# A change to a kernel

A Trainium2 kernel in raw Bass. Each change is traced through the code before it is run; then its result is given, and at the end why.

## The inputs

From the reference program:

~~~python
kernel_name = 'mk_adj_seq_d2_adj_r2_020cd6'
~~~

The reference program's inputs, by name, type and shape:

~~~text
x: float32 [64, 128, 256]
adj: int32 [64, 128, 128]
L0_gnn_ln1_g: float32 [256]
L0_gnn_ln1_b: float32 [256]
L0_gnn_ln2_g: float32 [256]
L0_gnn_ln2_b: float32 [256]
L0_gnn_wq: float32 [256, 256]
L0_gnn_bq: float32 [256]
L0_gnn_wk: float32 [256, 256]
L0_gnn_bk: float32 [256]
L0_gnn_wv: float32 [256, 256]
L0_gnn_bv: float32 [256]
L0_gnn_wo: float32 [256, 256]
L0_gnn_bo: float32 [256]
L0_gnn_w1: float32 [256, 1024]
L0_gnn_b1: float32 [1024]
L0_gnn_w2: float32 [1024, 256]
L0_gnn_b2: float32 [256]
L1_gnn_Wq: float32 [256, 256]
L1_gnn_bq: float32 [256]
L1_gnn_Wk: float32 [256, 256]
L1_gnn_bk: float32 [256]
L1_gnn_Wv: float32 [256, 256]
L1_gnn_bv: float32 [256]
L1_gnn_gamma: float32 [256]
L1_gnn_beta: float32 [256]
~~~

## The kernel

This version passes the check below. Parts that the changes do not touch are left out, as marked.

~~~python
import concourse.bass as bass
from concourse import mybir
from contextlib import ExitStack
F32 = mybir.dt.float32
F32R = mybir.dt.float32r
I32 = mybir.dt.int32
ALU = mybir.AluOpType
ACT = mybir.ActivationFunctionType
B, N, F = 64, 128, 256
H = 8
D = F // H
FF = 4 * F
G = 4
GROUPS = B // G
KH = F // 128
MC = FF // 128
GN = G * N
GF = G * F
PAIR = 2
ROUNDS = 4
SLOTS = 2 * ROUNDS
HOPS = 4
ALPHA = 0.1
# ... lines 24 to 27 left out
QSCALE = 1.0 / float(D) ** 0.5
# ... lines 29 to 35 left out
def graph_transformer(nc, x, adj, vec_cols, vec_rows, wq, wk, wv, wo, w1, w2, hwq, hwk, hwv, out):
# ... lines 37 to 39 left out
    def sb(stack, name, shape, dt=F32):
        return stack.enter_context(nc.sbuf_tensor(name, shape, dt))
    def sem(name):
        return outer.enter_context(nc.semaphore(name))
# ... lines 44 to 48 left out
    with outer:
        bank = [outer.enter_context(nc.psum_tensor(f"bank{i}", [128, 512], F32)) for i in range(8)]
        acts = sb(outer, "acts", [128, GROUPS * GF])
# ... lines 52 to 64 left out
        xn = sb(outer, "xn", [128, G, F])
        xnT = tuple(sb(outer, f"xnT_{p}", [128, KH, GN], F32R) for p in ("hi", "lo"))
        def split_weight(stack, name, shape):
            return tuple(sb(stack, f"{name}_{part}", shape, F32R) for part in ("hi", "lo"))
        wq_s = split_weight(outer, "wq", [128, KH, F])
        wk_s = split_weight(outer, "wk", [128, KH, F])
        wv_s = split_weight(outer, "wv", [128, KH, F])
# ... lines 72 to 91 left out
        m_t_ready = sem("m_t_ready")
        m_hi_ready = sem("m_hi_ready")
        m_lo_ready = sem("m_lo_ready")
        up_ready = sem("up_ready")
        down_done = sem("down_done")
# ... lines 97 to 103 stand in the diff
        tr = bank[4:6]
        def mlp_norm_stats(dve, g):
            for j in range(G):
                last = nc.vector.bn_stats(stats[:, j, :], acts[:, bass.ds(g * GF + j * F, F)])
# ... lines 108 to 126 left out
        def mlp_transpose(pe, g):
            pe.wait_ge(m_normed, g + 1)
            for half in range(KH):
# ... lines 130 to 132 left out
                last.then_inc(m_t_ready, 1)
# ... lines 134 to 139 left out
        def mlp_add_down(dve, g):
            dve.wait_ge(b2_added, g + 1)
            dve.wait_ge(down_done, g * MC + MC)
            for i in range(2):
                where = acts[:, bass.ds(g * GF + i * PAIR * F, PAIR * F)]
                nc.vector.tensor_tensor(where, bank[6 + i][:, :], where, ALU.add).then_inc(x2_added, 1)
        def mlp_split_high(act, g):
            for half in range(KH):
                act.wait_ge(m_t_ready, g * 2 + half + 1)
                nc.scalar.activation(xnT[0][:, half, :], tr[half][:, :], ACT.Copy).then_inc(m_hi_ready, 1)
        def split_low(dve, g, hi_ready, lo_ready):
            for half in range(KH):
# ... lines 152 to 157 stand in the diff
                    last = nc.tensor.transpose(lin[half][:, j * N:(j + 1) * N],
                                               xn[:, j, half * 128:(half + 1) * 128], ident[:, :])
                last.then_inc(proj_ready, 1)
            def feature_major(which, half):
# ... lines 162 to 165 left out
                last.then_inc(proj_ready, 1)
            def node_major(which, pair):
# ... lines 168 to 174 left out
                last.then_inc(proj_ready, 1)
# ... lines 176 to 187 left out
        def attention_phase():
            s = ExitStack()
            with s:
# ... lines 191 to 194 left out
                qT = [sb(s, f"qT{i}", [128, KH, GN]) for i in range(2)]
# ... lines 196 to 204 left out
                score_bank, pt_bank, lin = bank[0:2], bank[2:4], bank[4:6]
# ... lines 206 to 235 left out
                resid_ready = sem("resid_ready")
# ... lines 237 to 241 left out
                proj_ready = sem("proj_ready")
# ... lines 243 to 250 left out
                pt_copied = sem("pt_copied")
# ... lines 252 to 272 left out
                cur_units_at = {6: (0, 1), 7: (2, 3)}
                prev_units_at = {1: (4,), 2: (5,), 3: (6, 7)}
# ... lines 275 to 277 left out
                def _(sp):
                    def load(g, par):
                        sp.dma_start(xin[par][:, :, :], x[g, :, :, :]).then_inc(x_loaded[par], 16)
                        sp.dma_start(adj_sb[par][:, :, :], adj[g, :, :, :]).then_inc(adj_loaded[par], 16)
# ... lines 282 to 292 left out
                def _(pool):
# ... lines 294 to 300 left out
                    def root(g):
                        wait_apart(pool, moments_ready, g + 1, pool_waits)
                        nc.gpsimd.tensor_scalar(var_eps[:, :], moments[:, :, 1], EPS, None, ALU.add)\
                            .then_inc(var_ready, 1)
                        pool.wait_ge(var_ready, g + 1)
                        nc.gpsimd.tensor_tensor(rstd[:, :], var_eps[:, :], neg_half[:, :], ALU.pow)\
                            .then_inc(rstd_ready, 1)
                    def mask(g, par, early, step):
# ... lines 309 to 330 left out
                    def normalise_round(g, slot):
                        pair, r = slot // ROUNDS, slot % ROUNDS
                        pool.wait_ge(shares_ready, g * SLOTS + slot + 1)
                        part = probs[pair][:, :, r:H:4, :]
# ... lines 335 to 385 left out
                    def transpose_probs(g, unit, early):
                        graph, half = unit // 2, unit % 2
                        pair = graph // PAIR
                        if unit % 4 == 0:
                            pe.wait_ge(normalised, g * SLOTS + ROUNDS * pair + ROUNDS)
                        if not early:
                            pe.wait_ge(pt_copied, g * SLOTS + unit - 1)
                        for c in range(4):
                            last = nc.tensor.transpose(pt_bank[unit % 2][:, c * N:(c + 1) * N],
                                                       probs[pair][:, graph % PAIR, 4 * half + c, :], ident[:, :])
                        last.then_inc(pt_ready, 1)
# ... lines 397 to 504 left out
                def _(act):
# ... lines 506 to 513 left out
                    def project(g, par, chunk, early):
# ... lines 515 to 518 left out
                        elif chunk < 4:
# ... lines 520 to 522 left out
                            nc.scalar.activation(qT[par][:, h, :], lin[h][:, :], ACT.Identity,
                                                 scale=-QSCALE, bias=q_bias[:, h:h + 1])\
# ... lines 525 to 542 left out
                    def copy_probs(g, unit, early):
                        act.wait_ge(pt_ready, g * SLOTS + unit + 1)
                        if not early:
                            act.wait_ge(pv_ready, g * SLOTS + unit - 1)
                        nc.scalar.activation(probsT[unit % 2][:, :], pt_bank[unit % 2][:, :], ACT.Copy)\
                            .then_inc(pt_copied, 1)
# ... lines 549 to 573 left out
                def _(dve):
# ... lines 575 to 592 left out
                    def mask_round(g, par, slot, early):
# ... lines 594 to 673 left out
                    def fold_biases():
# ... lines 675 to 677 left out
                        nc.vector.tensor_tensor(q_bias[:, :], fold_bank[:, fold_at["wq"]:fold_at["wq"] + KH],
                                                cols[:, COLS["bq"]], ALU.add).then_inc(col_biases_ready, 1)
                        nc.vector.tensor_tensor(cv[:, :], fold_bank[:, fold_at["wv"]:fold_at["wv"] + KH],
                                                cols[:, COLS["bv"]], ALU.add).then_inc(cv_ready, 1)
# ... lines 682 to 703 left out
                    def group(g, par, cur, prev, nxt):
                        for slot in range(SLOTS):
# ... lines 706 to 722 left out
                            if cur and not nxt and slot == 1:
                                dve.wait_ge(proj_ready, GROUPS * 8 - 6)
# ... lines 725 to 739 left out
                            if cur and not prev and slot == 3:
                                dve.wait_ge(fold_ready, 1)
                                nc.vector.tensor_tensor(b1_folded[:, :], wo_bank[:, 0:MC], cols[:, COLS["b1"]],
                                                        ALU.add).then_inc(b1_ready, 1)
                    run(dve, group)
        def mlp_phase():
            s = ExitStack()
            with s:
# ... lines 748 to 772 left out
                def _(pool):
                    def group(g, prev, nxt):
                        pool.wait_ge(m_normed, g + 1)
                        where = group_acts(g).rearrange("p (j f) -> p j f", j=G)
                        nc.gpsimd.tensor_tensor(where, where, row("b2").unsqueeze(1).broadcast_to([128, G, F]),
                                                ALU.add).then_inc(b2_added, 1)
                        if nxt:
                            mlp_root(pool, g + 1)
# ... lines 781 to 787 stand in the diff
                        if not early:
                            pe.wait_ge(gelu_done, g * MC + m - RING + 1)
                        mlp_up(g, m)
                    def down_chunk(g, m, early):
                        pe.wait_ge(hid_split, g * MC + m + 1)
                        if m == 0 and not early:
                            pe.wait_ge(x2_added, g * 2)
# ... lines 795 to 802 left out
                    def group(g, prev, nxt):
# ... lines 804 to 807 left out
                                down_chunk(g, m - 2, early=not prev)
# ... lines 809 to 815 stand in the diff
                            down_chunk(g, m, early=False)
                    run(pe, group)
                @block.scalar
                def _(act):
                    def group(g, prev, nxt):
# ... lines 821 to 828 left out
                        else:
                            for half in range(KH):
                                act.wait_ge(h_proj_ready, half + 1)
# ... lines 832 to 835 left out
                def _(dve):
# ... lines 837 to 845 left out
                    def group(g, prev, nxt):
                        for m in range(MC):
# ... lines 848 to 853 left out
                                mlp_norm_stats(dve, g + 1)
# ... lines 855 to 864 stand in the diff
                            split_low(dve, 0, h_hi_ready, h_lo_ready)
                    def refill_weight(i):
                        hi, lo = (wq_s, wk_s, wv_s)[i]
# ... lines 868 to 873 left out
        def hop_phase():
            s = ExitStack()
            with s:
# ... lines 877 to 883 stand in the diff
                z0 = [sb(s, f"z0{i}", [128, G, F]) for i in range(2)]
                z0_part = [sb(s, f"z0_part{i}", [128, G, F]) for i in range(2)]
                resid = [sb(s, f"resid{i}", [128, G, F]) for i in range(2)]
                probs = [sb(s, f"h_probs{i}", [128, PAIR, H, N]) for i in range(2)]
                least = [sb(s, f"h_least{i}", [128, PAIR * H]) for i in range(2)]
# ... lines 889 to 896 stand in the diff
                dve_waits = sem("h_dve_waits")
# ... lines 898 to 902 left out
                resid_ready = sem("h_resid_ready")
                proj_ready, hi_ready, lo_ready = h_proj_ready, h_hi_ready, h_lo_ready
# ... lines 905 to 907 left out
                round_kept = sem("round_kept")
                round_masked = sem("h_round_masked")
                exp_done = sem("h_exp_done")
                pt_ready = sem("h_pt_ready")
# ... lines 912 to 934 stand in the diff
                    return g * 8 + (8 if par else 16)
                def run(engine, group, drain):
                    group(0, 0, cur=True, prev=False, nxt=True, tail=False)
                    group(1, 1, cur=True, prev=True, nxt=True, tail=False)
                    for i in range(1, GROUPS // 2 - 1):
                        group(i * 2, 0, cur=True, prev=True, nxt=True, tail=True)
                        group(i * 2 + 1, 1, cur=True, prev=True, nxt=True, tail=True)
                    group(GROUPS - 2, 0, cur=True, prev=True, nxt=True, tail=True)
# ... lines 943 to 952 stand in the diff
                    def load(g, par):
                        sp.dma_start(adj_sb[par][:, :, :], adj[g, :, :, :]).then_inc(adj_loaded[par], 16)
                    def store(g, pair):
                        sp.wait_ge(y_ready, g * 2 + pair + 1)
                        sp.dma_start(out[g, :, PAIR * pair:PAIR * (pair + 1), :], y[pair][:, :, :])\
                            .then_inc(y_free[pair], 16)
                    load(0, 0)
# ... lines 960 to 976 stand in the diff
                def _(pool):
                    def mask(g, par, early):
                        if not early:
                            pool.wait_ge(round_masked, (g - 1) * SLOTS)
                        wait_apart(pool, adj_loaded[par], loaded(g, par), pool_waits)
                        nc.gpsimd.tensor_scalar(fill[par][:, :, :], adj_sb[par][:, :, :], 0.0, HOP_MASK,
                                                ALU.is_equal, ALU.mult).then_inc(fill_ready, 1)
                        wait_apart(pool, fill_ready, g + 1, pool_waits)
                        nc.gpsimd.tensor_scalar(keep[par][:, :, :], fill[par][:, :, :], -1.0 / HOP_MASK, 1.0,
# ... lines 986 to 999 stand in the diff
                        pair, r = slot // ROUNDS, slot % ROUNDS
                        pool.wait_ge(shares_ready, n + 1)
                        part = probs[pair][:, :, r:H:4, :]
                        nc.gpsimd.tensor_tensor(
                            part, part, shares[slot % 2][:, :, :].unsqueeze(3)
                            .broadcast_to([128, PAIR, KH, N]), ALU.mult).then_inc(normalised, 1)
                    def root(n):
                        wait_apart(pool, moments_ready, n + 1, pool_waits)
                        nc.gpsimd.tensor_scalar(var_eps[:, 0:PAIR], moments[:, 0:PAIR, 1], EPS, None, ALU.add)\
                            .then_inc(var_ready, 1)
                        pool.wait_ge(var_ready, n + 1)
                        nc.gpsimd.tensor_tensor(rstd[:, 0:PAIR], var_eps[:, 0:PAIR], neg_half[:, 0:PAIR], ALU.pow)\
                            .then_inc(rstd_ready, 1)
                    mask(0, 0, early=True)
                    def group(g, par, cur, prev, nxt, tail):
                        for slot in range(SLOTS):
                            if prev and slot == 0:
# ... lines 1017 to 1044 stand in the diff
                        elif chunk == 1:
                            if not first:
# ... lines 1047 to 1057 left out
                    def scores(g, par, slot, early):
                        if slot == 0:
                            pe.wait_ge(proj_copied, g * 4 + 4)
                        if not early:
                            pe.wait_ge(round_kept, g * SLOTS + slot)
                        score_rounds(score_bank, qT[par], kT[par], slot // ROUNDS, slot % ROUNDS)\
                            .then_inc(scores_ready, 1)
                    def transpose_probs(g, unit, early):
                        graph, half = unit // 2, unit % 2
                        pair = graph // PAIR
                        if unit % 4 == 0:
                            pe.wait_ge(normalised, g * SLOTS + ROUNDS * pair + ROUNDS)
                        if not early:
                            pe.wait_ge(pt_copied, g * SLOTS + unit - 1)
                        for c in range(4):
                            last = nc.tensor.transpose(pt_bank[unit % 2][:, c * N:(c + 1) * N],
                                                       probs[pair][:, graph % PAIR, 4 * half + c, :], ident[:, :])
                        last.then_inc(pt_ready, 1)
                    def forward_products(to, z_, pair):
# ... lines 1077 to 1086 left out
                    def back_transposes(to, zT_):
                        for j in range(PAIR):
                            for half in range(KH):
                                transpose = nc.tensor.transpose(
# ... lines 1091 to 1127 stand in the diff
                                    project(g + 1, 1 - par, chunk)
# ... lines 1129 to 1171 stand in the diff
                    def project(g, par, chunk, early):
                        act.wait_ge(proj_ready, g * 8 + chunk + 1)
                        if chunk < 2:
                            nc.scalar.activation(xsT[0][:, chunk, :], lin[chunk][:, :], ACT.Copy)\
# ... lines 1176 to 1187 left out
                    def exponentials(g, slot, early):
# ... lines 1189 to 1192 left out
                        for j in range(PAIR):
                            for half in range(KH):
                                h = r + 4 * half
                                last = nc.scalar.activation(
                                    probs[pair][:, j, h, :], probs[pair][:, j, h, :], ACT.Exp, scale=-1.0,
                                    bias=least[pair][:, j * H + h:j * H + h + 1],
                                    accum_out=sums[slot % 2][:, j, half:half + 1])
                        last.then_inc(exp_done, 1)
                    def copy_probs(g, unit, early):
# ... lines 1202 to 1259 stand in the diff
                    def values(g, par, p, early):
                        dve.wait_ge(proj_ready, g * 8 + 7 + p)
# ... lines 1262 to 1268 left out
                    def keep_round(g, par, slot, early):
# ... lines 1270 to 1275 left out
                        nc.vector.tensor_tensor(
# ... lines 1277 to 1279 left out
                            .broadcast_to([128, PAIR, KH, N]), ALU.mult).then_inc(round_kept, 1)
                    def mask_round(g, par, slot):
                        pair, r = slot // ROUNDS, slot % ROUNDS
                        wait_apart(dve, round_kept, g * SLOTS + slot + 1, dve_waits)
# ... lines 1284 to 1291 left out
                    def invert_sums(g, slot, early):
                        n = g * SLOTS + slot
                        if not early:
                            dve.wait_ge(normalised, n - 1)
# ... lines 1296 to 1320 stand in the diff
                        wait_apart(dve, stats_ready, n + 1, dve_waits)
                        for j in range(PAIR):
                            last = nc.vector.bn_aggr(moments[:, j, :], stats[:, j, :])
                        last.then_inc(moments_ready, 1)
                    def final_centre(g, pair):
                        n = g * 2 + pair
                        dve.wait_ge(rstd_ready, n + 1)
                        for j in range(PAIR):
                            last = nc.vector.scalar_tensor_tensor(
                                out=y[pair][:, j, :], in0=y[pair][:, j, :], scalar=moments[:, j, 0:1],
                                in1=row("gamma"), op0=ALU.subtract, op1=ALU.mult)
                        last.then_inc(centred, 1)
                    def final_scale(g, pair):
                        n = g * 2 + pair
                        dve.wait_ge(centred, n + 1)
                        for j in range(PAIR):
                            last = nc.vector.scalar_tensor_tensor(
                                out=y[pair][:, j, :], in0=y[pair][:, j, :], scalar=rstd[:, j:j + 1],
                                in1=row("beta"), op0=ALU.mult, op1=ALU.add)
                        last.then_inc(y_ready, 1)
# ... lines 1341 to 1413 stand in the diff
            with att_stack:
# ... lines 1415 to 1449 left out
~~~

## The check

Each version is built for the chip and then run in the instruction-level simulator with its race detector on. The run must end, and the outputs must be finite and agree with the reference within bounds. A version can fail by a data race, a semaphore race, a deadlock, NaN or inf, wrong values, a read of memory that it has not written, or a refusal by the build. The simulator fills memory that was never written with NaN and refuses most reads of bytes that still belong to an earlier tile.

## Change 1, to the kernel above

~~~diff
--- before.py
+++ after.py
@@ -97,7 +97,6 @@
         b2_added = sem("b2_added")
         x2_added = sem("x2_added")
         RING = 4
-        xs_ready = sem("xs_ready")
         h_proj_ready = sem("h_proj_ready")
         h_hi_ready = sem("xsT_hi_ready")
         h_lo_ready = sem("xsT_lo_ready")
@@ -152,6 +151,8 @@
                 dve.wait_ge(hi_ready, g * 2 + half + 1)
                 nc.vector.tensor_tensor(xnT[1][:, half, :], tr[half][:, :], f32(xnT[0][:, half, :]),
                                         ALU.subtract).then_inc(lo_ready, 1)
+        def group_x(g):
+            return acts[:, g * GF:(g + 1) * GF].rearrange("p (j f) -> p j f", j=G)
         def pe_project(pe, lin, xn, act_s, weights, proj_ready):
             def transpose(half):
                 for j in range(G):
@@ -781,7 +782,7 @@
                     run(pool, group)
                 @block.tensor
                 def _(pe):
-                    hop_transpose = pe_project(pe, tr, xn, xnT, None, h_proj_ready)[0]
+                    hop_transpose = pe_project(pe, tr, group_x(0), xnT, None, h_proj_ready)[0]
                     def up_chunk(g, m, early):
                         if m == 0:
                             pe.wait_ge(m_lo_ready, g * 2 + 2)
@@ -809,7 +810,7 @@
                         if nxt:
                             mlp_transpose(pe, g + 1)
                         else:
-                            pe.wait_ge(xs_ready, 1)
+                            pe.wait_ge(x2_added, 2)
                             for half in range(KH):
                                 hop_transpose(half)
                         for m in (MC - 2, MC - 1):
@@ -855,10 +856,6 @@
                             if nxt and m == 4:
                                 dve.wait_ge(m_t_ready, g * 2 + 2)
                                 mlp_normalise(dve, g + 1)
-                            if not nxt and m == 4:
-                                dve.wait_ge(m_t_ready, GROUPS * 2)
-                                nc.vector.tensor_copy(xn[:, :, :].rearrange("p j f -> p (j f)"), acts[:, 0:GF])\
-                                    .then_inc(xs_ready, 1)
                         if nxt:
                             split_low(dve, g + 1, m_hi_ready, m_lo_ready)
                         else:
@@ -877,7 +874,6 @@
                 adj_sb = [sb(s, f"h_adj_sb{i}", [128, G, N], I32) for i in range(2)]
                 keep = [sb(s, f"keep{i}", [128, G, N]) for i in range(2)]
                 fill = [sb(s, f"fill{i}", [128, G, N]) for i in range(2)]
-                xs = [xn, sb(s, "xs1", [128, G, F])]
                 xsT = xnT
                 qT = [sb(s, f"h_qT{i}", [128, KH, GN]) for i in range(2)]
                 kT = [sb(s, f"h_kT{i}", [128, KH, GN]) for i in range(2)]
@@ -889,8 +885,8 @@
                 sums = [sb(s, f"h_sums{i}", [128, PAIR, KH]) for i in range(2)]
                 shares = [sb(s, f"shares{i}", [128, PAIR, KH]) for i in range(2)]
                 probsT = [sb(s, f"h_probsT{i}", [128, 4, 4 * N]) for i in range(2)]
-                zT = sb(s, "zT", [128, PAIR, KH * N])
-                z = sb(s, "z", [128, PAIR, F])
+                zT = [sb(s, f"zT{i}", [128, PAIR, KH * N]) for i in range(2)]
+                z = [sb(s, f"z{i}", [128, PAIR, F]) for i in range(2)]
                 y = [sb(s, f"y{i}", [128, PAIR, F]) for i in range(2)]
                 score_bank, pt_bank, lin = bank[0:2], bank[2:4], bank[4:6]
                 fwd_bank, back_bank = bank[6], bank[7]
@@ -912,23 +908,17 @@
                 pt_copied = sem("h_pt_copied")
                 shares_ready = sem("shares_ready")
                 normalised = sem("normalised")
-                fwd_ready = sem("fwd_ready")
-                zT_copied = sem("zT_copied")
-                back_ready = sem("back_ready")
-                z_ready = sem("z_ready")
+                fwd_ready = [sem(f"fwd_ready{i}") for i in range(2)]
+                zT_copied = [sem(f"zT_copied{i}") for i in range(2)]
+                back_ready = [sem(f"back_ready{i}") for i in range(2)]
+                z_ready = [sem(f"z_ready{i}") for i in range(2)]
                 stats_ready = sem("h_stats_ready")
                 moments_ready = sem("h_moments_ready")
                 var_ready = sem("h_var_ready")
                 rstd_ready = sem("h_rstd_ready")
                 centred = sem("centred")
                 y_ready = sem("y_ready")
-                lane_zT = qT[0][:, 0, :].rearrange("p (j n) -> p j n", j=PAIR)
-                lane_z = qT[0][:, 1, :].rearrange("p (j f) -> p j f", j=PAIR)
                 lane_fwd, lane_back_bank = score_bank
-                lane_fwd_ready = sem("lane_fwd_ready")
-                lane_zT_copied = sem("lane_zT_copied")
-                lane_back_ready = sem("lane_back_ready")
-                lane_z_ready = sem("lane_z_ready")
                 last = GROUPS - 1
                 y_free = [sem(f"y_free{i}") for i in range(2)]
                 def loaded(g, par):
@@ -943,10 +933,13 @@
                     group(GROUPS - 1, 1, cur=True, prev=True, nxt=False, tail=True)
                     drain()
                 chunks_at = {1: (0, 1), 2: (2,), 3: (3,), 4: (4,), 5: (5,), 6: (6,)}
-                prev_units_at = {1: (4,), 2: (5,), 3: (6, 7)}
+                prev_units_at = {1: (4, 5), 2: (6, 7)}
                 cur_units_at = {6: (0, 1), 7: (2, 3)}
-                def hop_number(g, pair, hop):
-                    return g * 2 * HOPS + pair * HOPS + hop
+                prev_copies_at = {0: (2, 3), 2: (4, 5), 3: (6, 7)}
+                cur_copies_at = {7: (0, 1)}
+                hop_at = {0: (0, 0, 1), 1: (1, 3, 2), 2: (0, 1, 1), 3: (1, 0, 1),
+                          4: (0, 2, 1), 5: (1, 1, 1), 6: (0, 3, 1), 7: (1, 2, 1)}
+                final_at = {1: 0, 4: 1}
                 block = s.enter_context(nc.Block())
                 @block.sync
                 def _(sp):
@@ -960,17 +953,13 @@
                     load(1, 1)
                     for pair in range(2):
                         sp.sem_inc(y_free[pair], 16)
-                    def group(g, par, more):
-                        if more:
+                    for g in range(GROUPS + 2):
+                        if g + 2 < GROUPS:
                             sp.wait_ge(mask_ready, g + 1)
-                            load(g + 2, par)
-                        for pair in range(2):
-                            store(g, pair)
-                    for i in range(0, GROUPS // 2 - 1):
-                        group(i * 2, 0, True)
-                        group(i * 2 + 1, 1, True)
-                    group(GROUPS - 2, 0, False)
-                    group(GROUPS - 1, 1, False)
+                            load(g + 2, g % 2)
+                        if g >= 2:
+                            store(g - 2, 0)
+                            store(g - 2, 1)
                     for pair in range(2):
                         sp.wait_ge(y_free[pair], 16 * (GROUPS + 1))
                 @block.gpsimd
@@ -986,14 +975,14 @@
                                                 ALU.mult, ALU.add).then_inc(mask_ready, 1)
                     def z_parts(g, par, early):
                         if not early:
-                            pool.wait_ge(z_ready, (g - 1) * 2 * HOPS)
+                            pool.wait_ge(z_ready[1], (g - 1) * HOPS)
                         wait_apart(pool, z0_ready, g * 2 + 2, pool_waits)
                         nc.gpsimd.tensor_scalar(z0_part[par][:, :, :], z0[par][:, :, :], ALPHA, None, ALU.mult)\
                             .then_inc(z0_part_ready, 1)
                     def residual(g, par):
                         pool.wait_ge(z0_part_ready, g + 1)
-                        pool.wait_ge(xs_ready, g + 1)
-                        nc.gpsimd.tensor_tensor(resid[par][:, :, :], xs[par][:, :, :], z0_part[par][:, :, :],
+                        pool.wait_ge(x2_added, g * 2 + 2)
+                        nc.gpsimd.tensor_tensor(resid[par][:, :, :], group_x(g), z0_part[par][:, :, :],
                                                 ALU.add).then_inc(resid_ready, 1)
                     def normalise_round(g, slot):
                         n = g * SLOTS + slot
@@ -1017,28 +1006,26 @@
                                 normalise_round(g - 1, SLOTS - 1)
                             if cur and slot > 0:
                                 normalise_round(g, slot - 1)
-                            if cur and slot == 1:
+                            if nxt and slot == 1:
+                                mask(g + 1, 1 - par, early=not prev)
+                            if tail and slot in final_at:
+                                root((g - 2) * 2 + final_at[slot])
+                            if slot == 4:
                                 z_parts(g, par, early=isinstance(g, int) and g < 2)
-                            if tail and slot == 2:
-                                root((g - 2) * 2 + 1)
-                            if cur and slot == 2:
+                            if slot == 5:
                                 residual(g, par)
-                            if nxt and slot == 5:
-                                mask(g + 1, 1 - par, early=not prev)
-                            if prev and slot == 5:
-                                root((g - 1) * 2)
                     def drain():
                         normalise_round(last, SLOTS - 1)
-                        for n in (last * 2 - 1, last * 2, last * 2 + 1):
+                        for n in range(last * 2 - 2, last * 2 + 2):
                             root(n)
                     run(pool, group, drain)
                 @block.tensor
                 def _(pe):
                     def project(g, par, chunk, first=False):
                         transpose, feature_major, node_major = pe_project(
-                            pe, lin, xs[par], xsT, {"q": wq_s, "k": wk_s, "v": wv_s}, proj_ready)
+                            pe, lin, group_x(g), xsT, {"q": wq_s, "k": wk_s, "v": wv_s}, proj_ready)
                         if chunk == 0:
-                            pe.wait_ge(xs_ready, g + 1)
+                            pe.wait_ge(x2_added, g * 2 + 2)
                             if not first:
                                 pe.wait_ge(z0_ready, g * 2 - 1)
                             transpose(0)
@@ -1091,37 +1078,34 @@
                                     to[:, j * F + half * 128:j * F + (half + 1) * 128],
                                     zT_[:, j, half * N:(half + 1) * N], ident[:, :])
                         return transpose
-                    def forward(g, par, pair, hop, early):
-                        n = hop_number(g, pair, hop)
+                    def forward(g, par, pair, hop, bank_free=True, to=fwd_bank):
+                        n = g * HOPS + hop
                         if hop == 0:
                             pe.wait_ge(pt_copied, g * SLOTS + 4 * pair + 4)
                             pe.wait_ge(z0_ready, g * 2 + 2)
-                            if early:
-                                pe.wait_ge(x2_added, GROUPS * 2)
-                            else:
-                                pe.wait_ge(zT_copied, n)
                         else:
-                            pe.wait_ge(z_ready, n)
-                        forward_products(fwd_bank, z if hop else z0[par][:, PAIR * pair:PAIR * (pair + 1), :],
-                                         pair).then_inc(fwd_ready, 1)
-                    def back(g, pair, hop, early):
-                        n = hop_number(g, pair, hop)
-                        pe.wait_ge(zT_copied, n + 1)
-                        if hop == 0 and not early:
-                            pe.wait_ge(z_ready, n)
-                        back_transposes(back_bank, zT).then_inc(back_ready, 1)
+                            pe.wait_ge(z_ready[pair], n)
+                        if not bank_free:
+                            pe.wait_ge(zT_copied[1 - pair], n + 2 if pair else n - 1)
+                        forward_products(to, z[pair] if hop else z0[par][:, PAIR * pair:PAIR * (pair + 1), :],
+                                         pair).then_inc(fwd_ready[pair], 1)
+                    def back(g, pair, hop, bank_free=True, to=back_bank):
+                        n = g * HOPS + hop
+                        pe.wait_ge(zT_copied[pair], n + 1)
+                        if not bank_free:
+                            pe.wait_ge(z_ready[1 - pair], n + 2 if pair else n - 1)
+                        back_transposes(to, zT[pair]).then_inc(back_ready[pair], 1)
                     for chunk in range(2, 7):
                         project(0, 0, chunk, first=True)
                     def group(g, par, cur, prev, nxt, tail):
-                        first = isinstance(g, int) and g == 1
+                        second = g == 1
                         for slot in range(SLOTS):
-                            if cur and slot % 2 == 0:
+                            if slot % 2 == 0:
                                 scores(g, par, slot, early=not prev and slot < 2)
-                            if tail and slot == 0:
-                                back(g - 2, 1, HOPS - 1, early=False)
-                            if prev and slot > 0:
-                                back(g - 1, (slot - 1) // HOPS, (slot - 1) % HOPS, early=first and slot == 1)
-                            if cur and slot == 0:
+                            pair, hop, ago = hop_at[slot - 1] if slot else (1, 2, 2)
+                            if g >= ago:
+                                back(g - ago, pair, hop, bank_free=second and pair == 0 and hop < 2)
+                            if slot == 0:
                                 project(g, par, 7)
                             if nxt:
                                 for chunk in chunks_at.get(slot, ()):
@@ -1129,43 +1113,38 @@
                             if prev:
                                 for unit in prev_units_at.get(slot, ()):
                                     transpose_probs(g - 1, unit, early=False)
-                            if cur:
-                                for unit in cur_units_at.get(slot, ()):
-                                    transpose_probs(g, unit, early=not prev and unit < 2)
-                            if prev:
-                                forward(g - 1, 1 - par, slot // HOPS, slot % HOPS, early=first and slot == 0)
-                    def lane_forward(hop):
-                        if hop == 0:
-                            pe.wait_ge(pt_copied, GROUPS * SLOTS)
-                            pe.wait_ge(round_kept, GROUPS * SLOTS)
-                        else:
-                            pe.wait_ge(lane_z_ready, hop)
-                        forward_products(lane_fwd, lane_z if hop else z0[1][:, PAIR:2 * PAIR, :], 1)\
-                            .then_inc(lane_fwd_ready, 1)
-                    def lane_back(hop):
-                        pe.wait_ge(lane_zT_copied, hop + 1)
-                        back_transposes(lane_back_bank, lane_zT).then_inc(lane_back_ready, 1)
+                            for unit in cur_units_at.get(slot, ()):
+                                transpose_probs(g, unit, early=not prev and unit < 2)
+                            pair, hop, ago = hop_at[slot]
+                            if second and slot == 0:
+                                pe.wait_ge(x2_added, GROUPS * 2)
+                            if g >= ago:
+                                forward(g - ago, (g - ago) % 2, pair, hop,
+                                        bank_free=second and pair == 0 and hop < 2)
                     def drain():
-                        back(last - 1, 1, HOPS - 1, early=False)
-                        forward(last, 1, 0, 0, early=False)
-                        back(last, 0, 0, early=False)
-                        forward(last, 1, 0, 1, early=False)
+                        back(last - 1, 1, 2, bank_free=False)
+                        forward(last, 1, 0, 0, bank_free=False)
+                        pe.wait_ge(round_kept, GROUPS * SLOTS)
+                        forward(last - 1, 0, 1, 3, to=lane_fwd)
+                        back(last, 0, 0, bank_free=False)
                         transpose_probs(last, 4, early=False)
                         transpose_probs(last, 5, early=False)
-                        back(last, 0, 1, early=False)
+                        back(last - 1, 1, 3, to=lane_back_bank)
+                        forward(last, 1, 0, 1)
                         transpose_probs(last, 6, early=False)
                         transpose_probs(last, 7, early=False)
-                        forward(last, 1, 0, 2, early=False)
-                        lane_forward(0)
-                        back(last, 0, 2, early=False)
-                        forward(last, 1, 0, 3, early=False)
-                        lane_back(0)
-                        lane_forward(1)
-                        back(last, 0, 3, early=False)
-                        lane_back(1)
+                        back(last, 0, 1)
+                        forward(last, 1, 1, 0, to=lane_fwd)
+                        pe.wait_ge(z_ready[1], last * HOPS)
                         for hop in range(2, HOPS):
-                            lane_forward(hop)
-                            lane_back(hop)
+                            forward(last, 1, 0, hop)
+                            back(last, 1, hop - 2, to=lane_back_bank)
+                            forward(last, 1, 1, hop - 1, to=lane_fwd)
+                            back(last, 0, hop)
+                        for hop in range(2, HOPS):
+                            back(last, 1, hop, to=lane_back_bank)
+                            if hop + 1 < HOPS:
+                                forward(last, 1, 1, hop + 1, to=lane_fwd)
                     run(pe, group, drain)
                 @block.scalar
                 def _(act):
@@ -1202,58 +1181,51 @@
                         pair = unit // 4
                         act.wait_ge(pt_ready, g * SLOTS + unit + 1)
                         if unit % 4 == 0 and not early:
-                            act.wait_ge(fwd_ready, (g - 1) * 2 * HOPS + (pair + 1) * HOPS)
+                            act.wait_ge(fwd_ready[pair], g * HOPS)
                         nc.scalar.activation(probsT[pair][:, unit % 4, :], pt_bank[unit % 2][:, :], ACT.Copy)\
                             .then_inc(pt_copied, 1)
-                    def copy_hop(g, pair, hop, early):
-                        n = hop_number(g, pair, hop)
-                        act.wait_ge(fwd_ready, n + 1)
-                        if not early:
-                            act.wait_ge(back_ready, n)
-                        nc.scalar.activation(zT[:, :, :].rearrange("p j n -> p (j n)"), fwd_bank[:, :], ACT.Copy,
+                    def copy_hop(g, pair, hop, of=fwd_bank):
+                        act.wait_ge(fwd_ready[pair], g * HOPS + hop + 1)
+                        nc.scalar.activation(zT[pair][:, :, :].rearrange("p j n -> p (j n)"), of[:, :], ACT.Copy,
                                              scale=1.0 - ALPHA)\
-                            .then_inc(zT_copied, 1)
+                            .then_inc(zT_copied[pair], 1)
                     for chunk in range(2, 6):
                         project(0, 0, chunk, early=True)
                     def group(g, par, cur, prev, nxt, tail):
                         for slot in range(SLOTS):
-                            if tail and slot == 0:
-                                copy_hop(g - 2, 1, HOPS - 1, early=False)
-                            if prev and slot > 0:
-                                copy_hop(g - 1, (slot - 1) // HOPS, (slot - 1) % HOPS,
-                                         early=isinstance(g, int) and g == 1 and slot == 1)
+                            if prev:
+                                for unit in prev_copies_at.get(slot, ()):
+                                    copy_probs(g - 1, unit, early=g == 1)
                             if prev and slot == 0:
                                 exponentials(g - 1, SLOTS - 1, early=False)
-                            if cur and slot > 0:
+                            pair, hop, ago = hop_at[slot - 1] if slot else (1, 2, 2)
+                            if g >= ago:
+                                copy_hop(g - ago, pair, hop)
+                            if slot > 0:
                                 exponentials(g, slot - 1, early=not prev and slot < 3)
+                            for unit in cur_copies_at.get(slot, ()):
+                                copy_probs(g, unit, early=not prev)
                             if nxt:
                                 for chunk in chunks_at.get(slot, ()):
                                     if chunk < 6:
                                         project(g + 1, 1 - par, chunk, early=not prev)
-                            if prev:
-                                for unit in prev_units_at.get(slot, ()):
-                                    copy_probs(g - 1, unit, early=isinstance(g, int) and g == 1)
-                            if cur:
-                                for unit in cur_units_at.get(slot, ()):
-                                    copy_probs(g, unit, early=not prev)
-                    def lane_copy_hop(hop):
-                        act.wait_ge(lane_fwd_ready, hop + 1)
-                        if hop:
-                            act.wait_ge(lane_back_ready, hop)
-                        nc.scalar.activation(qT[0][:, 0, :], lane_fwd[:, :], ACT.Copy, scale=1.0 - ALPHA)\
-                            .then_inc(lane_zT_copied, 1)
                     def drain():
-                        copy_hop(last - 1, 1, HOPS - 1, early=False)
+                        copy_probs(last, 2, early=False)
+                        copy_probs(last, 3, early=False)
                         exponentials(last, SLOTS - 1, early=False)
-                        copy_hop(last, 0, 0, early=False)
-                        copy_hop(last, 0, 1, early=False)
-                        for unit in range(4, 8):
-                            copy_probs(last, unit, early=False)
-                        copy_hop(last, 0, 2, early=False)
-                        lane_copy_hop(0)
-                        copy_hop(last, 0, 3, early=False)
-                        for hop in range(1, HOPS):
-                            lane_copy_hop(hop)
+                        copy_hop(last - 1, 1, 2)
+                        copy_hop(last, 0, 0)
+                        copy_hop(last - 1, 1, 3, lane_fwd)
+                        copy_probs(last, 4, early=False)
+                        copy_probs(last, 5, early=False)
+                        copy_hop(last, 0, 1)
+                        copy_probs(last, 6, early=False)
+                        copy_probs(last, 7, early=False)
+                        copy_hop(last, 1, 0, lane_fwd)
+                        for hop in range(2, HOPS):
+                            copy_hop(last, 0, hop)
+                            copy_hop(last, 1, hop - 1, lane_fwd)
+                        copy_hop(last, 1, HOPS - 1, lane_fwd)
                     run(act, group, drain)
                 @block.vector
                 def _(dve):
@@ -1296,25 +1268,22 @@
                         dve.wait_ge(exp_done, n + 1)
                         nc.vector.reciprocal(shares[slot % 2][:, :, :], sums[slot % 2][:, :, :])\
                             .then_inc(shares_ready, 1)
-                    def take_hop(g, par, pair, hop):
+                    def take_hop(g, par, pair, hop, of=back_bank):
                         last_hop = hop == HOPS - 1
                         if last_hop:
                             dve.wait_ge(resid_ready, g + 1)
                             dve.wait_ge(y_free[pair], g * 16 + 16)
                         elif hop == 0:
                             dve.wait_ge(z0_part_ready, g + 1)
-                        dve.wait_ge(back_ready, hop_number(g, pair, hop) + 1)
-                        to = y[pair] if last_hop else z
+                        dve.wait_ge(back_ready[pair], g * HOPS + hop + 1)
+                        to = y[pair] if last_hop else z[pair]
                         part = resid[par] if last_hop else z0_part[par]
-                        nc.vector.tensor_tensor(to[:, :, :], back_bank[:, :].rearrange("p (j f) -> p j f", j=PAIR),
+                        nc.vector.tensor_tensor(to[:, :, :], of[:, :].rearrange("p (j f) -> p j f", j=PAIR),
                                                 part[:, PAIR * pair:PAIR * (pair + 1), :], ALU.add)\
-                            .then_inc(z_ready, 1)
-                    def final_stats(g, pair, in_lane=False):
+                            .then_inc(z_ready[pair], 1)
+                    def final_stats(g, pair):
                         n = g * 2 + pair
-                        if in_lane:
-                            dve.wait_ge(lane_z_ready, HOPS)
-                        else:
-                            dve.wait_ge(z_ready, (n + 1) * HOPS)
+                        dve.wait_ge(z_ready[pair], g * HOPS + HOPS)
                         for j in range(PAIR):
                             last = nc.vector.bn_stats(stats[:, j, :], y[pair][:, j, :])
                         last.then_inc(stats_ready, 1)
@@ -1341,73 +1310,50 @@
                     def final_norm(g, pair):
                         final_centre(g, pair)
                         final_scale(g, pair)
-                    def copy_x(g, par, early):
-                        if not early:
-                            dve.wait_ge(resid_ready, g - 1)
-                            dve.wait_ge(proj_ready, g * 8 - 14)
-                        nc.vector.tensor_copy(xs[par][:, :, :].rearrange("p j f -> p (j f)"),
-                                              acts[:, bass.ds(g * GF, GF)]).then_inc(xs_ready, 1)
-                    copy_x(1, 1, early=True)
                     mlp_add_down(dve, GROUPS - 1)
                     values(0, 0, 0, early=True)
                     def group(g, par, cur, prev, nxt, tail):
-                        early = isinstance(g, int) and g < 2
+                        early = g < 2
                         for slot in range(SLOTS):
-                            if cur:
-                                keep_round(g, par, slot, early=not prev)
-                            if tail and slot == 0:
-                                take_hop(g - 2, par, 1, HOPS - 1)
-                            if prev and slot > 0:
-                                take_hop(g - 1, 1 - par, (slot - 1) // HOPS, (slot - 1) % HOPS)
-                            if cur:
-                                mask_round(g, par, slot)
-                            if nxt and prev and slot == 0:
-                                copy_x(g + 1, 1 - par, early=early)
-                            if tail and slot == 2:
-                                final_stats(g - 2, 1)
-                            if tail and slot == 3:
-                                final_centre(g - 2, 1)
-                            if tail and slot == 4:
-                                final_scale(g - 2, 1)
-                            if prev and slot == 5:
-                                final_stats(g - 1, 0)
-                            if prev and slot == 7:
-                                final_norm(g - 1, 0)
+                            keep_round(g, par, slot, early=not prev)
+                            pair, hop, ago = hop_at[slot - 1] if slot else (1, 2, 2)
+                            if g >= ago:
+                                take_hop(g - ago, (g - ago) % 2, pair, hop)
+                            mask_round(g, par, slot)
+                            if tail and slot in final_at:
+                                final_stats(g - 2, final_at[slot])
+                            if tail and slot - 1 in final_at:
+                                final_centre(g - 2, final_at[slot - 1])
+                            if tail and slot - 2 in final_at:
+                                final_scale(g - 2, final_at[slot - 2])
                             if prev and slot == 0:
                                 invert_sums(g - 1, SLOTS - 1, early=False)
-                            if cur and slot > 0:
+                            if slot > 0:
                                 invert_sums(g, slot - 1, early=not prev and slot < 3)
-                            if cur and slot == 0:
+                            if slot == 0:
                                 values(g, par, 1, early=early)
                             if nxt and slot == 1:
                                 split_low(dve, g + 1, hi_ready, lo_ready)
                             if nxt and slot == 6:
                                 values(g + 1, 1 - par, 0, early=early)
-                    def lane_take_hop(hop):
-                        last_hop = hop == HOPS - 1
-                        if last_hop:
-                            dve.wait_ge(y_free[1], last * 16 + 16)
-                        dve.wait_ge(lane_back_ready, hop + 1)
-                        part = resid[1] if last_hop else z0_part[1]
-                        nc.vector.tensor_tensor(y[1][:, :, :] if last_hop else lane_z,
-                                                lane_back_bank[:, :].rearrange("p (j f) -> p j f", j=PAIR),
-                                                part[:, PAIR:2 * PAIR, :], ALU.add).then_inc(lane_z_ready, 1)
                     def drain():
-                        take_hop(last - 1, 0, 1, HOPS - 1)
                         invert_sums(last, SLOTS - 1, early=False)
+                        take_hop(last - 1, 0, 1, 2)
+                        final_stats(last - 1, 0)
                         take_hop(last, 1, 0, 0)
+                        final_norm(last - 1, 0)
+                        take_hop(last - 1, 0, 1, 3, lane_back_bank)
                         final_stats(last - 1, 1)
                         take_hop(last, 1, 0, 1)
                         final_norm(last - 1, 1)
-                        take_hop(last, 1, 0, 2)
-                        lane_take_hop(0)
-                        take_hop(last, 1, 0, 3)
-                        lane_take_hop(1)
+                        for hop in range(2, HOPS):
+                            take_hop(last, 1, 1, hop - 2, lane_back_bank)
+                            take_hop(last, 1, 0, hop)
+                        take_hop(last, 1, 1, 2, lane_back_bank)
                         final_stats(last, 0)
-                        lane_take_hop(2)
                         final_norm(last, 0)
-                        lane_take_hop(3)
-                        final_stats(last, 1, in_lane=True)
+                        take_hop(last, 1, 1, 3, lane_back_bank)
+                        final_stats(last, 1)
                         final_norm(last, 1)
                     run(dve, group, drain)
         with mlp_stack:
~~~

### Trace

1. Hunks, in order.
- `xs_ready` goes. `group_x(g)` is a view of `acts`.
- In the last MLP group PE transposes `group_x(0)` behind `x2_added` 2, and the DVE copy into `xn` goes.
- `xs` goes. `zT`, `z` and the four hop semaphores become pairs, and the lane buffers and semaphores go.
- New tables `prev_units_at`, `prev_copies_at`, `cur_copies_at`, `hop_at`, `final_at`.
- SP loop rewritten. Pool: `mask` at slot 1, `root` at 1 and 4, `z_parts` at 4, `residual` at 5.
- PE, ACT and DVE loops follow `hop_at`; `drain` is rewritten on banks 6, 7, 0, 1.

2. Space. `xs1` gave back 4·256·4 = 4096 bytes per partition. The second `zT` (2·256·4 = 2048) and second `z` (2048) take 4096, so SBUF does not grow. Semaphores: five removed by `xs_ready` and the lanes, four added.

3. Is `acts` ready wherever it is now read? `mlp_add_down` increments `x2_added` twice per group, so `g * 2 + 2` covers group g's columns. PE `project` chunk 0 and Pool `residual` both wait for it. Group 15 is added by the first DVE call of the hop phase, ahead of the group loop. No printed hop-phase line writes `acts`. The view is F32 in SBUF, legal for the transpose and for GpSimd.

4. The removed DVE block also waited on `m_t_ready`. Can the transposes of group 0 overwrite `tr` (banks 4, 5) while it is being read? `up_chunk(g, 0)` waited `m_lo_ready, g * 2 + 2` earlier on PE, and `split_low` is the last reader of `tr`. The old wait protected `xn`, which is no longer rewritten. Closed.

5. First trips on banks 6 and 7. In group 0, `g >= ago` never holds. In group 1 slot 0, PE waits `x2_added` 32, so the last down result has left both banks. Then `forward(0,0,0,0)`. Slot 1 does `back(0,0,0)`, and hop (1,3,2) is skipped. Slot 2's `forward(0,0,0,1)` has `bank_free` true but waits `z_ready[0]` 1; that take follows copy and back, so both banks are empty. Slot 3's pair 1 hop 0 waits `zT_copied[0]` n+2 = 2.

6. Steady bank order for group G: (0,0,G), (1,3,G-1), (0,1,G), (1,0,G), (0,2,G), (1,1,G), (0,3,G), (1,2,G). Pair 0 hop 1 has n = 4G+1 and waits count n-1 = 4G, exactly (1,3,G-1). Pair 0 hop 0 waits 4G-1, exactly (1,2,G-1). Pair 1 hop 3 of G-1 has n = 4G-1 and waits n+2 = 4G+1, exactly (0,0,G). Pair 1 hop 0 waits 4G+2, which is (0,1,G). The same counts hold for `fwd_bank` through `zT_copied` and for `back_bank` through `z_ready`.

7. Can `copy_hop` overwrite `zT[pair]` while a back transpose reads it, now that it no longer waits for `back_ready`? For hops 1 to 3, `forward` waited `z_ready[pair]`, which follows `back`. For hop 0, back of hop 3 stands earlier on PE; the Trainium skill's TensorE page states that matmuls complete in program order, so `fwd_ready` implies it. `z[pair]` is rewritten only after `back_ready`, which follows the forward that read it.

8. Middle group g: `probsT` and slots. Units 0 and 1 are transposed at slot 6, and ACT copies them at slot 7 behind `fwd_ready[0]` 4g, reached by PE's slot 6 forward. Units 2 and 3 are transposed at slot 7, need pt_copied 8g+1 and 8g+2 from ACT slot 7, and are copied at slot 0 of the next group, before PE's forward needs 8g+4. Units 4 and 5 are transposed at slot 1 and copied first at ACT slot 2, behind `fwd_ready[1]` 4g, which is PE's slot 1 forward of g-1 hop 3. Unit 6 on PE at slot 2 waits for unit 4's copy; ACT gets there needing only slot 1 work of PE. Units 6 and 7 are copied at slot 3 before pair 1 hop 0. No cycle appears.

9. Each forward of hops 1 to 3 at slot s needs its pair's take from slot s-1: (0,1) at 2 after 1, (1,0) then (1,1) at 5 after 4, (1,3) at 1 after slot 0's `(1, 2, 2)`. DVE reaches each take using ACT and PE work of that same slot.

10. `z0_part` and `resid` reuse. At slot 4, `z_parts(g)` waits `z_ready[1]` (g-1)·4. For g = 2 that is 4: group 0 pair 1 hop 3, taken at slot 2. Pair 0's reads came earlier on DVE. `residual` follows on Pool, so `resid[par]` is free too. `z0` for g+2 is first written at slot 6 of g+1, after DVE has taken pair 1 hop 0 at slot 4. The interior lines of `values` are left out; that printed dependency already orders this access.

11. Masks. `mask(g+1)` at slot 1 waits `round_masked` 8g, so group g-1's readers of that `fill` and `keep` have ended. SP has issued load g+1 after only the stores of group g-4, which were finished in group g-2.

12. Normalisation. In a tail group, pair 0 runs stats, centre, scale at slots 1, 2, 3 and pair 1 at 4, 5, 6. `root(n+1)` needs the later `moments_ready`, after scale n. For `y[0]` of g-1 at slot 7, store g-2 is enabled at slot 3; for `y[1]` of g-2 at slot 2, store g-3 came from the previous group. SP stores 0 to 15, and the final count is 16·17.

13. Drain, last = 15. `back(14,1,2)` waits `z_ready[0]` 60, met. `forward(15,0,0)` waits `zT_copied[1]` 59 and pt_copied 124; ACT copies units 2 and 3 first. `round_kept` 128 frees banks 0 and 1. `forward(14,1,3)` raises `fwd_ready[1]` to 60, releasing copies of units 4 and 5. `back(14,1,3)` needs `zT_copied[1]` 60, which ACT supplies before those copies. Units 6 and 7 then bring pt_copied to 128 for `forward(15,1,0)`. PE waits `z_ready[1]` 60, freeing bank 1 before group 15's back writes there.

14. Remaining drain hops: PE needs take(0,1), take(1,0), take(0,2), take(1,1), take(1,2) in turn. DVE's printed order delivers take(1,0), take(0,2), take(1,1), take(0,3), take(1,2). ACT copies (0,2), (1,1), (0,3), (1,2), (1,3), matching. Pool's roots 28 to 31 match the four stats. take(0,3) needs `y_free[0]` 256, given by store 14 after `final_norm(14,0)`.

15. The riskiest new access is `back_bank` and `fwd_bank` shared by two interleaved chains. The `n + 2 if pair else n - 1` waits close it, with the group 1 exceptions covered by `x2_added` 32 and `z_ready[0]`. The left-out lines are a residual risk, but no printed fault emerged. A pass is forecast.

Verdict before the run: it passes the check (chance of passing: 87 in 100).

### Result

The version passed the check.

## Why change 1 passed

A near version deadlocked:

~~~text
DeadlockException: Deadlock detected!
simulate(): machine quiescent with 39 timeline(s) still parked — deadlock:
  core 0 I-10094: parked on SemWait { wait: SyncWait { sync_type: semaphore, id: 189, ant_name: Some("round_kept"), wait_mode: sem_ge_imm, wait_value: Some(20), wait_reg: None }, receive_overhead_ns: 29 }
  core 0 I-15043: parked on SemWait { wait: SyncWait { sync_type: semaphore, id: 190, ant_name: Some("h_round_masked"), wait_mode: sem_ge_imm, wait_value: Some(20), wait_reg: None }, receive_overhead_ns: 4 }
[cut]
~~~

From that version to this one:

~~~diff
--- before.py
+++ after.py
@@ -954,15 +954,11 @@
                     for pair in range(2):
                         sp.sem_inc(y_free[pair], 16)
-                    def group(g, par, more):
-                        if more:
+                    for g in range(GROUPS + 2):
+                        if g + 2 < GROUPS:
                             sp.wait_ge(mask_ready, g + 1)
-                            load(g + 2, par)
-                        for pair in range(2):
-                            store(g, pair)
-                    for i in range(0, GROUPS // 2 - 1):
-                        group(i * 2, 0, True)
-                        group(i * 2 + 1, 1, True)
-                    group(GROUPS - 2, 0, False)
-                    group(GROUPS - 1, 1, False)
+                            load(g + 2, g % 2)
+                        if g >= 2:
+                            store(g - 2, 0)
+                            store(g - 2, 1)
                     for pair in range(2):
                         sp.wait_ge(y_free[pair], 16 * (GROUPS + 1))
~~~

The easiest place to break was SP's queue. `mask(g + 1, 1 - par, early=not prev)` now runs at Pool slot 1. The results of group g-2 finish only at slots 3 and 6 of group g (`final_at = {1: 0, 4: 1}`, with the scale two slots later).

In the near version, `store(g, pair)` follows each `load(g + 2, par)`. `load(3, 1)` therefore stands behind both stores of group 0, which need `y_ready` 1 and 2. In group 2, Pool waits in `mask(3)` for that load. `root(0)` stands behind the mask, and DVE's `final_centre(0, 0)` at slot 2 waits for its `rstd_ready` 1. That is a cycle.

The message fits. DVE has finished rounds 0 to 2 of group 2, which is count 19. PE's `scores` at slot 4 waits for `round_kept` 20, and ACT's exponentials of slot 3 likely wait for `h_round_masked` 20 (that line is left out). Both are consequences, and the printed part does not name the SP or Pool waits.

In the passing version, `load(g + 2, g % 2)` follows only stores up to g-3, complete at slot 6 of group g-1. `mask(g + 2)` comes at slot 1 of group g+1. The rule is from the code: a queue blocked on a wait issues nothing behind it.

The earlier kernel kept the old SP order safely because it masked at slot 5, after `final_scale(g - 2, 1)` at slot 4.

The trace in hindsight. The forecast was right. Step 11 decided it: load g+1 stands behind only the stores up to g-4, finished in group g-2. It did not spell out the cycle through `mask`, `root` and `y_ready`, but its count excludes it.

Step 3 is false in "No printed hop-phase line writes `acts`". `mlp_add_down(dve, GROUPS - 1)` runs there and writes group 15's columns. `x2_added` 32 orders that write before group 15 is read.

The bank, drain and space counts recompute as written. The pass settles, for the simulator, the residual doubt of step 15 about the left-out lines. Step 10 leaned on a printed dependency for the left-out part of `values`. No chip run is printed (not run).

To carry over. When a consumer such as `mask` moves earlier in a group while the results that a store waits for come later, check on the DMA-issuing queue which stores stand before the load that the consumer needs, and in which group and slot each of them can complete.
